# A change to a kernel

A Trainium2 kernel in Tile for eight cores. Each change is traced through the code before it is run; then its result is given, and at the end why.

## The inputs

From the reference program:

~~~python
kernel_name = 'mk_decoder_preln_d1_seqx_r4_139960'
~~~

The reference program's inputs, by name, type and shape, before any split over the cores:

~~~text
x: bfloat16 [8, 112, 512]
ctx_2048: bfloat16 [8, 375, 512]
L0_attn_W_K: bfloat16 [16, 128, 512]
L0_attn_W_Q: bfloat16 [16, 128, 512]
L0_attn_W_V: bfloat16 [16, 128, 512]
L0_attn_W_O: bfloat16 [512, 2048]
L0_xattn_Wq: bfloat16 [512, 512]
L0_xattn_Wk: bfloat16 [512, 512]
L0_xattn_Wv: bfloat16 [512, 512]
L0_ffn_gate_w: bfloat16 [8, 512]
L0_ffn_expert_gate: bfloat16 [8, 352, 512]
L0_ffn_expert_up: bfloat16 [8, 352, 512]
L0_ffn_expert_down: bfloat16 [8, 512, 352]
L0_ffn_shared_gate: bfloat16 [704, 512]
L0_ffn_shared_up: bfloat16 [704, 512]
L0_ffn_shared_down: bfloat16 [512, 704]
~~~

## The kernel

This version passes the check below. Parts that the changes do not touch are left out, as marked.

~~~python
from concourse import bass, mybir
from concourse.kernels.custom_comms.mesh import (
    tile_mesh_allgather_device,
    tile_mesh_alltoall_device,
)
from concourse.masks import make_identity
A = ("core_a", "core_b", "hbm")
BF = mybir.dt.bfloat16
F32 = mybir.dt.float32
U32 = mybir.dt.uint32
I32 = mybir.dt.int32
SEED = float(0x5F3759DF - 0x400000)
ACT = mybir.ActivationFunctionType
OP = mybir.AluOpType
AX = mybir.AxisListType
G8 = [list(range(8))]
PE_ = {mybir.EngineType.PE}
ALL3 = {mybir.EngineType.PE, mybir.EngineType.DVE, mybir.EngineType.Activation}
ALL4 = {mybir.EngineType.PE, mybir.EngineType.DVE, mybir.EngineType.Activation, mybir.EngineType.Pool}
T = 112
D = 512
M = 375
KT = 125
I = 352
CAP = 64
BOUND = 4.0
ISH = 88
NEG = -1.0e10 / 128.0**0.5
# ... lines 29 to 43 left out
def kernel(tc, ins, outs):
    nc = tc.nc
    V, S, P, TE = nc.vector, nc.scalar, nc.gpsimd, nc.tensor
    with tc.sbuf_pool(name="sb", bufs=1) as sb:
        def tl(shape, dt, name, tag=None, bufs=1):
            return sb.tile(shape, dt, name=name, tag=tag or name, bufs=bufs)
        n_ps = [0]
        cur = [None]
        def ptile(shape, dt, name, tag, bufs):
            n_ps[0] += 1
            return cur[0].tile(shape, dt, name=f"{name}_{n_ps[0]}", tag=tag, bufs=bufs)
        def pbk(shape, dt, name):
            return ptile(shape, dt, name, "bk", 8)
        n_st = [0]
        def st():
            n_st[0] += 1
            return f"s{n_st[0]}"
        n_ev = [0]
        def evac(out, in_, eng=None):
            if eng is None:
                eng = "v" if n_ev[0] % 2 == 0 else "s"
                n_ev[0] += 1
            if eng == "v":
                V.tensor_copy(out=out, in_=in_)
            else:
                S.copy(out=out, in_=in_)
        xb = tl([T, D], BF, "xb")
# ... lines 71 to 77 left out
        for i, k in enumerate(("q", "k", "v")):
            nc.sync.dma_start(out=xw_n[:, i, :], in_=ins[f"L0_xattn_W{k}"][:, :])
        ctx_n = tl([KT, 3, D], BF, "ctxn")
        nc.sync.dma_start(out=ctx_n[:], in_=ins["ctx_2048"][0].rearrange("(k p) d -> p k d", p=KT))
        wz = tl([128, D], BF, "wz")
        V.memset(wz[:].bitcast(F32), 0.0)
# ... lines 84 to 92 left out
        S.activation(out=warm[:], in_=warm[:], func=ACT.Exp)
        kpad = tl([KT, 3, 32, 32], BF, "kpad")
        V.memset(kpad[:].rearrange("p k h d -> p (k h d)").bitcast(F32), 0.0)
        V.memset(kpad[:, :, :, 16:17], 1.0)
        vaug = tl([KT, 3, 32, 32], BF, "vaug")
        S.mul(out=vaug[:].rearrange("p k h d -> p (k h d)").bitcast(F32), in_=warm[0:KT, :].to_broadcast([KT, 1536]), mul=0.0)
        def rsqrt(y, hx, tmp):
            return [
                lambda: V.tensor_scalar(out=y.bitcast(I32), in0=hx.bitcast(I32), scalar1=-0.5, scalar2=SEED, op0=OP.mult, op1=OP.add),
                lambda: V.tensor_tensor(out=tmp, in0=y, in1=y, op=OP.mult),
                lambda: V.tensor_tensor(out=tmp, in0=tmp, in1=hx, op=OP.mult),
                lambda: V.scalar_tensor_tensor(out=tmp, in0=tmp, scalar=5.0 / 3.0, in1=tmp, op0=OP.subtract, op1=OP.mult),
                lambda: V.scalar_tensor_tensor(out=y, in0=tmp, scalar=1.25, in1=y, op0=OP.add, op1=OP.mult),
            ]
        A2A, AG = {"rearrange": "R P S F -> S P R F"}, {"repeat": "R p f -> S p R f"}
        def exchange(outs, n, stream=None):
            return tc.collective(replica_groups=G8, shared_outs=outs, sems=n, stream=stream or st())
        def send(cc, i, out, in_, kind):
            cc.wait_inc(cc.sems[i], cc.remote_dma_broadcast_einops(out, in_, remote_sem=cc.sems[i], **kind), acquire=[out])
        def layernorm(src, name, st=None):
            if st is None:
                st = tl([T, 6], F32, f"st{name}")
                V.bn_stats(out=st[:], in_=src)
# ... lines 116 to 124 left out
        def transpose_tokens(xn, name):
            pt = pbk([128, 4, T], BF, f"pt{name}")
            for c in range(4):
                TE.transpose(pt[:, c, :], xn[:, c * 128:(c + 1) * 128], ident[0:T, 0:T])
            xt = tl([128, 4, T], BF, f"xt{name}")
            V.tensor_copy(out=xt[:], in_=pt[:])
            return xt
        with tc.psum_pool(name="ps1", bufs=1) as ps1:
            cur[0] = ps1
            with tc.manual_schedule(engines=ALL4):
                pw = pbk([128, 512], F32, "pwz")
                def warm_up(n, first=False, last=False):
                    for i in range(n):
                        TE.matmul(pw[:], lhsT=wz[:, 0:128], rhs=wz[:], start=first and i == 0, stop=last and i == n - 1)
# ... lines 139 to 147 left out
                def w_trans(i, eng):
                    pt = pbk([128, 4, 256], BF, "ptw")
                    for h in range(2):
                        for c in range(4):
                            TE.transpose(pt[:, c, h * 128:(h + 1) * 128], wqkv_n[i][:, h, c * 128:(c + 1) * 128], ident[:])
                    w = tl([128, 4, 256], BF, f"w{i}T")
                    evac(w[:], pt[:], eng)
                    wT.append(w)
# ... lines 156 to 159 left out
                w_trans(1, "v")
                pt = pbk([128, 3, 4, 64], BF, "ptx")
                for w in (1, 0, 2):
                    for c in range(4):
# ... lines 164 to 170 left out
                def late(t, first, src, gate):
                    P.tensor_copy(out=first, in_=gate)
                    nc.sync.dma_start(out=t, in_=src)
# ... lines 174 to 193 left out
                P.memset(ones[:], 1.0)
                nbound = tl([KT, 1], F32, "nbound")
                P.memset(nbound[:], -BOUND)
                iota8 = tl([T, 8], F32, "iota8")
# ... lines 198 to 203 left out
                def a_qk(h):
                    for w, dst, sc in ((wT[0], qT, 128.0**-0.5), (wT[1], kT, None)):
                        for half in range(2):
# ... lines 207 to 215 left out
                            o = dst[:, h, half * 448:half * 448 + 448]
                            if sc is None:
                                evac(o, pp[:], "sv"[half])
                            elif half == 0:
                                S.mul(out=o, in_=pp[:], mul=sc)
                            else:
                                V.tensor_scalar_mul(out=o, in0=pp[:], scalar1=sc)
                def a_v():
                    for bp in range(4):
                        pp = pbk([T, 512], F32, "pv")
                        for j in range(2):
                            for c in range(4):
                                TE.matmul(pp[:, j * 256:j * 256 + 256], lhsT=xnTv[:, bp * 2 + j, c, :], rhs=wT[2][:, c, :], start=c == 0, stop=c == 3)
                        evac(vtok[:, bp * 2:bp * 2 + 2, :, 0:128], pp[:].rearrange("p (b h f) -> p b h f", b=2, h=2), "sv"[bp % 2])
                def sl(g, j):
                    a = (g % 2) * 4 + j
                    return slice(a * T, a * T + T)
                pes, zns = {}, {}
                rcs = tl([T, 16], F32, "rcs")
                def a_s2(g):
                    h = g // 2
                    pST = pbk([T, 4, T], F32, "pST")
                    for j in range(4):
                        TE.matmul(pST[:, j, :], lhsT=kT[:, h, sl(g, j)], rhs=qT[:, h, sl(g, j)], start=True, stop=False)
                        TE.matmul(pST[:, j, :], lhsT=mask[:], rhs=ident[0:T, 0:T], start=False, stop=True)
                    pe = tl([T, 4, T], BF, f"pe{g}", tag="pe", bufs=4)
                    S.activation(out=pe[:], in_=pST[:], func=ACT.Exp)
                    pes[g] = pe
                def a_s3(g):
# ... lines 245 to 247 left out
                    for u in range(2):
# ... lines 249 to 253 left out
                        if u == 0:
                            V.tensor_tensor(out=zn[:, 0:2, :], in0=pz[:, :, 0:128], in1=rc.unsqueeze(2).to_broadcast([T, 2, 128]), op=OP.mult)
                        else:
                            for i in range(2):
                                S.mul(out=zn[:, 2 + i, :], in_=pz[:, i, 0:128], mul=rc[:, i:i + 1])
                def a_s4(g):
                    h = g // 2
                    pt = pbk([128, 4, T], BF, "ptz")
                    for j in range(4):
                        TE.transpose(pt[:, j, :], zns[g][:, j, :], ident[0:T, 0:T])
                    evac(zT[:, h, (g % 2) * 4:(g % 2) * 4 + 4, :], pt[:], "sv"[g % 2])
                a_qk(0)
                cT = tl([128, 4, 3, KT], BF, "cT")
                for k in range(3):
                    pt = pbk([128, 4, 128], BF, "ptc")
                    for c in range(4):
                        TE.transpose(pt[:, c, 0:KT], ctx_n[:, k, c * 128:(c + 1) * 128], ident[0:KT, 0:KT])
                    evac(cT[:, :, k, :], pt[:, :, 0:KT], "svs"[k])
                a_v()
                pt = pbk([128, 2, D], BF, "pto")
# ... lines 274 to 292 left out
                a_s3(1)
                kraw = tl([KT, 3, 32, 16], F32, "kraw", tag="xnT")
                sqk = tl([KT, 3, 32, 16], F32, "sqk")
                ssk = tl([KT, 3, 32], F32, "ssk")
                sskf = ssk[:].rearrange("p k h -> p (k h)")
                rk = tl([KT, 2, 96], F32, "rk")
                kTx = tl([128, 8, M], BF, "kTx")
                def kv_mm(k, w):
                    pp = pbk([KT, 512], F32, "pkv")
                    for c in range(4):
                        TE.matmul(pp[:].rearrange("p (r j) -> p r j", r=8), lhsT=cT[:, c, k, :], rhs=xwTv[:, :, 1 + w, c, :], start=c == 0, stop=c == 3)
                    return pp[:].rearrange("p (h d t) -> p h d t", h=16, t=2)
                def kv_out(k, w, kv, eng):
                    hs = slice(16 * w, 16 * w + 16)
                    evac(kraw[:, k, hs], kv[:, :, :, 0], eng)
                    evac(vaug[:, k, hs, 0:16], kv[:, :, :, 1], eng)
                def kv_proj(k):
                    kv_out(k, 0, kv_mm(k, 0), "s")
                    kv_out(k, 1, kv_mm(k, 1), "v")
                def k_square(k):
                    S.activation(out=sqk[:, k], in_=kraw[:, k], func=ACT.Square)
                def k_sum(k):
                    V.tensor_reduce(out=ssk[:, k, :], in_=sqk[:, k], axis=AX.X, op=OP.add)
                def k_norm(o):
                    y, hx, tmp = rk[:, 0, o], sskf[:, o], rk[:, 1, o]
                    V.tensor_scalar(out=hx, in0=hx, scalar1=16e-6, scalar2=0.5 / 2.25, op0=OP.add, op1=OP.mult)
                    return rsqrt(y, hx, tmp)
                def k_scale(k, h0, h1, eng=P):
                    eng.tensor_tensor(out=kpad[:, k, h0:h1, 0:16], in0=kraw[:, k, h0:h1], in1=rk[:, 0, k * 32 + h0:k * 32 + h1].unsqueeze(2).to_broadcast([KT, h1 - h0, 16]), op=OP.mult)
                def k_trans(k, g0, g1, pt=None):
                    pt = pbk([128, 8, 128], BF, "ptk") if pt is None else pt
                    for g in range(g0, g1):
                        TE.transpose(pt[:, g, 0:KT], kpad[:, k, 4 * g:4 * g + 4, :].rearrange("p h d -> p (h d)"), ident[0:KT, 0:KT])
                    return pt
                def k_move(k, g0, g1, eng, pt):
                    evac(kTx[:, g0:g1, k * KT:(k + 1) * KT], pt[:, g0:g1, 0:KT], eng)
            with exchange([zr[:]], 2, "z") as cc:
                with tc.manual_schedule(engines=ALL4):
# ... lines 331 to 362 left out
                            TE.transpose(pt_g[:, c, i, :], sg_n[:, i, c * 128:(c + 1) * 128], ident[0:ISH, 0:ISH])
                    sg_s = tl([128, 4 * 2 * ISH], BF, "sgs")
                    evac(sg_s[:], pt_g[:].rearrange("p c w j -> p (c w j)"), "v")
                    pt_d = pbk([ISH, D], BF, "ptsd")
                    for c in range(4):
                        TE.transpose(pt_d[:, c * 128:(c + 1) * 128], sd_n[:, c, :], ident[:])
                    sd_s = tl([ISH, D], BF, "sds")
                    kv11 = kv_mm(1, 1)
                    evac(sd_s[:], pt_d[:], "s")
                    pS = pbk([T, T], F32, "fS")
                    pST = pbk([T, T], F32, "fST")
                    pz = pbk([T, 129], F32, "fz")
                    pt = pbk([128, T], BF, "ftz")
                    kv20 = kv_mm(2, 0)
                    po = [pbk([T, 256], F32, "po") for _ in range(2)]
                    for a in range(2):
                        TE.matmul(po[a][:], lhsT=ident[0:T, 0:T], rhs=xb[:, 256 * a:256 * a + 256], start=True, stop=False)
                sbad_v = nc.values_load(sbad[0:1, 0:1], min_val=0, max_val=1)
                with tc.If(sbad_v > 0):
                    with tc.For_i(0, 8) as b:
                        fv = tl([T, 1, 2, 129], BF, "sfv")
                        nc.sync.dma_start(out=fv[:], in_=vtok[:, bass.ds(b, 1), :, :])
                        for h in range(2):
                            fq = tl([128, 1, T], BF, f"sfq{h}")
                            nc.sync.dma_start(out=fq[:], in_=qT[:, h:h + 1, bass.ds(b * T, T)])
                            fk = tl([128, 1, T], BF, f"sfk{h}")
                            nc.sync.dma_start(out=fk[:], in_=kT[:, h:h + 1, bass.ds(b * T, T)])
                            TE.matmul(pS[:], lhsT=fq[:, 0, :], rhs=fk[:, 0, :], start=True, stop=False)
                            TE.matmul(pS[:], lhsT=ident[0:T, 0:T], rhs=mask[:], start=False, stop=True)
                            ng = tl([T, 1], F32, f"sng{h}")
                            V.tensor_reduce(out=ng[:], in_=pS[:], axis=AX.X, op=OP.max, negate=True)
                            lm = tl([T, T], BF, f"slm{h}")
                            V.tensor_scalar(out=lm[:], in0=mask[:], scalar1=ng[:], scalar2=None, op0=OP.add)
                            TE.matmul(pST[:], lhsT=fk[:, 0, :], rhs=fq[:, 0, :], start=True, stop=False)
                            TE.matmul(pST[:], lhsT=lm[:], rhs=ident[0:T, 0:T], start=False, stop=True)
                            fpe = tl([T, T], BF, f"spe{h}")
                            S.activation(out=fpe[:], in_=pST[:], func=ACT.Exp)
                            TE.matmul(pz[:], lhsT=fpe[:], rhs=fv[:, 0, h, :], start=True, stop=True)
                            frc = tl([T, 1], F32, f"src{h}")
                            V.reciprocal(out=frc[:], in_=pz[:, 128:129])
                            fz = tl([T, 128], BF, f"sfz{h}")
                            V.tensor_scalar(out=fz[:], in0=pz[:, 0:128], scalar1=frc[:], scalar2=None, op0=OP.mult)
                            TE.transpose(pt[:], fz[:], ident[0:T, 0:T])
                            fzt = tl([128, 1, T], BF, f"szt{h}")
                            S.copy(out=fzt[:, 0, :], in_=pt[:])
                            nc.sync.dma_start(out=zT[:, h, bass.ds(b, 1), :], in_=fzt[:])
                with tc.manual_schedule(engines=ALL4):
                    for h in range(2):
                        send(cc, h, zr[:, h], zT[:, h], A2A)
            with tc.manual_schedule(engines=ALL4):
                sgT = tl([128, 8, 4 * 2 * ISH], BF, "sgT")
                tile_mesh_allgather_device(tc, sgT[:], sg_s[:], "R p f -> S p R f", replica_groups=G8, stream="z")
                sgTv = sgT[:].rearrange("p r (c w j) -> p r c w j", c=4, w=2)
                eg_n = tl([128, 2, 3, D], BF, "egn")
                me = nc.sync.partition_id()
                for i, k in enumerate(("gate", "up")):
                    w = ins[f"L0_ffn_expert_{k}"][bass.ds(me, 1), :, :]
                    late(eg_n[:, i, 0:2, :], eg_n[0:1, i, 0, 0:1], w[:, 0:256, :].rearrange("e (c p) d -> p (e c) d", p=128), zr[0:1, 1, 0, 0:1])
                    late(eg_n[0:96, i, 2, :], eg_n[0:1, i, 2, 0:1], w[:, 256:352, :].rearrange("e p d -> p (e d)"), zr[0:1, 1, 0, 0:1])
                ed_n = tl([128, 4, I], BF, "edn")
                late(ed_n[:], ed_n[0:1, 0, 0:1], ins["L0_ffn_expert_down"][bass.ds(me, 1), :, :].rearrange("e (c p) f -> p (e c) f", p=128), zr[0:1, 1, 0, 0:1])
                nm1 = tl([T, 1], F32, "nm1")
                V.tensor_scalar_mul(out=nm1[:], in0=mv1[:, 0:1], scalar1=-1.0)
                k_square(0)
                kv_out(1, 1, kv11, "v")
                kv_out(2, 0, kv20, "s")
                k_square(1)
                S.activation(out=sqk[:, 2, 0:16], in_=kraw[:, 2, 0:16], func=ACT.Square)
                k_sum(0)
                k_sum(1)
                V.tensor_reduce(out=ssk[:, 2, 0:16], in_=sqk[:, 2, 0:16], axis=AX.X, op=OP.add)
                for f in k_norm(slice(0, 80)):
                    f()
                k_scale(1, 0, 32)
                k_scale(2, 0, 16)
                x1 = tl([T, D], F32, "x1", tag="wQn")
                x1b = tl([T, D], BF, "x1b")
                xt2 = tl([128, 4, T], BF, "xt2")
                st2 = tl([T, 2, 6], F32, "st2")
                def out_proj(a, h):
                    for r in range(8):
                        TE.matmul(po[a][:], lhsT=zr[:, h, r, :], rhs=woTv[:, r, h, 256 * a:256 * a + 256], start=False, stop=h == 1 and r == 7)
                def x1_out(a):
                    ds_ = slice(256 * a, 256 * a + 256)
                    S.activation(out=x1b[:, ds_], in_=po[a][:], func=ACT.Identity, bias=nm1[:])
                    S.copy(out=x1[:, ds_], in_=po[a][:])
                def x1_trans(a):
                    pt = pbk([128, 2, T], BF, "pt2")
                    for c in range(2):
                        TE.transpose(pt[:, c, :], x1b[:, 256 * a + c * 128:256 * a + c * 128 + 128], ident[0:T, 0:T])
                    V.tensor_copy(out=xt2[:, 2 * a:2 * a + 2, :], in_=pt[:])
                    if a == 0:
                        k_scale(0, 0, 32, V)
                    V.bn_stats(out=st2[:, a, :], in_=x1b[:, 256 * a:256 * a + 256])
                def q_mm(u, cs):
                    for c in cs:
                        TE.matmul(pqb[u][:].rearrange("p (r j) -> p r j", r=4), lhsT=xt2[:, c, :], rhs=xwTv[:, 4 * u:4 * u + 4, 0, c, :], start=c == 0, stop=c == 3)
                out_proj(0, 0)
                out_proj(0, 1)
                out_proj(1, 0)
                x1_out(0)
                x1_trans(0)
                out_proj(1, 1)
                x1_out(1)
                pqb = [pbk([T, 256], F32, "pq") for _ in range(2)]
                pqs = [pq[:].rearrange("p (h d) -> p h d", h=16) for pq in pqb]
                pk0 = k_trans(0, 0, 8)
                x1_trans(1)
                q_mm(0, (0, 1))
                q_mm(1, (0, 1))
                q_mm(0, (2, 3))
                q_mm(1, (2, 3))
                k_move(0, 0, 8, "s", pk0)
                mv2 = tl([T, 2], F32, "mv2")
                V.bn_aggr(out=mv2[:], in_=st2[:].rearrange("p a f -> p (a f)"))
                e2 = tl([T, 1], F32, "e2")
                V.tensor_scalar(out=e2[:], in0=mv2[:, 1:2], scalar1=1e-5, scalar2=8e-6 / 36.0, op0=OP.add, op1=OP.mult)
                pk1 = k_trans(1, 0, 8)
                pk2 = k_trans(2, 0, 4)
                kv = kv_mm(2, 1)
                sq = tl([T, 32, 16], F32, "sqq", tag="wKn")
                ssq = tl([T, 32], F32, "ssq")
                rq = tl([T, 32], F32, "rq")
                rqt = tl([T, 32], F32, "rqt")
                qTx = tl([128, 8, T], BF, "qTx")
                def q_sum(u):
                    hs = slice(16 * u, 16 * u + 16)
                    V.tensor_reduce(out=ssq[:, hs], in_=sq[:, hs], axis=AX.X, op=OP.add)
                def q_norm(u):
                    hs = slice(16 * u, 16 * u + 16)
                    V.tensor_scalar(out=ssq[:, hs], in0=ssq[:, hs], scalar1=0.5 / 36.0, scalar2=e2[:], op0=OP.mult, op1=OP.add)
                    for f in rsqrt(rq[:, hs], ssq[:, hs], rqt[:, hs]):
                        f()
                    V.tensor_tensor(out=qpad[:, hs, 0:16], in0=pqs[u], in1=rq[:, hs].unsqueeze(2).to_broadcast([T, 16, 16]), op=OP.mult)
                def q_trans(u, pt):
                    for g in range(4):
                        TE.transpose(pt[:, g, :], qpad[:, 16 * u + 4 * g:16 * u + 4 * g + 4, :].rearrange("p h d -> p (h d)"), ident[0:T, 0:T])
                    return pt
                def q_move(u, pt):
                    evac(qTx[:, 4 * u:4 * u + 4, :], pt[:], "v")
                for u in range(2):
                    S.activation(out=sq[:, 16 * u:16 * u + 16], in_=pqs[u], func=ACT.Square)
                q_sum(0)
                q_norm(0)
                ptq = q_trans(0, pbk([128, 4, T], BF, "ptq"))
                q_sum(1)
                q_move(0, ptq)
                q_norm(1)
                sdT = tl([ISH, 8, D], BF, "sdT")
                tile_mesh_allgather_device(tc, sdT[:], sd_s[:], "R p f -> S p R f", replica_groups=G8, stream="z")
                k_move(1, 0, 8, "s", pk1)
                k_move(2, 0, 4, "s", pk2)
                kv_out(2, 1, kv, "s")
                x1c = tl([T, D], F32, "x1c", tag="won")
                P.tensor_scalar(out=x1c[:], in0=x1[:], scalar1=mv1[:, 0:1], scalar2=None, op0=OP.subtract)
        with tc.psum_pool(name="ps2", bufs=1, reuse_waits="tile") as ps2:
            cur[0] = ps2
            x2 = tl([T, D], F32, "x2", tag="wVn")
            st3 = tl([T, 2, 6], F32, "st3")
            def x_probs(kt_, q, bias, pe, u):
                pST = ptile([KT, 2, 512], F32, "xST", "xs", 2)
                for k in range(3):
                    for i2 in range(2):
                        i = 2 * u + i2
                        TE.matmul(pST[:, i2, k * T:(k + 1) * T], lhsT=kt_[32 * i:32 * i + 32, k * KT:(k + 1) * KT], rhs=q[32 * i:32 * i + 32, :], start=True, stop=True, tile_position=(32 * i, 0))
                S.activation(out=pe[:, 2 * u:2 * u + 2].rearrange("p i k t -> p i (k t)"), in_=pST[:, :, 0:3 * T], func=ACT.Exp, bias=bias)
            def x_values(va, pe):
                po = ptile([128, T], F32, "po", "po", 1)
                for k in range(3):
                    for i in range(4):
                        TE.matmul(po[32 * i:32 * i + 32, :], lhsT=va[:, k, i, :], rhs=pe[:, i, k, :], start=k == 0, stop=k == 2, tile_position=(0, 32 * i))
                ob = tl([128, T], BF, f"xob{n_ps[0]}", tag="xob", bufs=2)
                V.tensor_copy(out=ob[:], in_=po[:])
                return ob
            PIECE = ((0, 6), (6, 8))
            x2b = tl([T, D], BF, "x2b")
            def x_finish(n, pt):
                g0, g1 = PIECE[n]
                nh = 4 * (g1 - g0)
                ds_ = slice(g0 * 64, g1 * 64)
                p = pt[:, g0:g1, :].rearrange("p g (i d) -> p (g i) d", i=4)
                rc = tl([T, 24], F32, f"xrc{n}")
                at = tl([T, 24, 16], F32, f"xat{n}")
                af = at[:, 0:nh, :].rearrange("p h d -> p (h d)")
                eng = P if n == 0 else V
                return [
                    lambda: V.reciprocal(out=rc[:, 0:nh], in_=p[:, :, 16]),
                    lambda: V.tensor_tensor(out=at[:, 0:nh, :], in0=p[:, :, 0:16], in1=rc[:, 0:nh].unsqueeze(2).to_broadcast([T, nh, 16]), op=OP.mult),
                    lambda: V.tensor_tensor(out=x2b[:, ds_], in0=x1c[:, ds_], in1=af, op=OP.add),
                    lambda: eng.tensor_tensor(out=x2[:, ds_], in0=x1[:, ds_], in1=af, op=OP.add),
                    lambda: V.bn_stats(out=st3[:, n, :], in_=x2[:, ds_]),
                ]
            mv3 = tl([T, 2], F32, "mv3")
            rs3 = tl([T, 2], F32, "rs3")
            nmr = tl([T, 2], F32, "nmr")
            def ln3():
                V.bn_aggr(out=mv3[:], in_=st3[:].rearrange("p a f -> p (a f)"))
                V.tensor_scalar_add(out=rs3[:, 0:1], in0=mv3[:, 1:2], scalar1=1e-5)
                P.tensor_tensor(out=rs3[:, 1:2], in0=rs3[:, 0:1], in1=mhalf[:], op=OP.pow)
                P.tensor_scalar(out=nmr[:, 0:1], in0=mv3[:, 0:1], scalar1=rs3[:, 1:2], scalar2=-1.0, op0=OP.mult, op1=OP.mult)
            def route(pt, cs, xtr, eng):
                for c in cs:
                    TE.transpose(pt[:, c - cs[0], :], x2b[:, c * 128:(c + 1) * 128], ident[0:T, 0:T])
                evac(xtr[:, cs[0]:cs[-1] + 1, :], pt[:, 0:len(cs), :], eng)
            def route_mm(pl, xtr, cs):
                for c in cs:
                    for u in range(2):
                        TE.matmul(pl[:], lhsT=xtr[:, c, :], rhs=gwT[:, c, u, :], start=c == 0 and u == 0, stop=c == 3 and u == 1)
            CH = ((0, 128), (128, 128), (256, 96))
            egT = tl([128, 2, 4, I], BF, "egT")
            def eg_trans(i, cp):
                pt = pbk([128, 2, 512], BF, "pte") if cur[0] is not ps2 else ptile([128, 2, 2, 512], BF, "pte", "xs", 2)[:, 0]
                for cc in range(2):
                    c = cp * 2 + cc
                    for m, (o, n) in enumerate(CH):
                        TE.transpose(pt[:, cc, o:o + n], eg_n[0:n, i, m, c * 128:(c + 1) * 128], ident[0:n, 0:n])
                return pt
            def eg_evac(i, cp, pt):
                evac(egT[:, i, cp * 2:cp * 2 + 2, :], pt[:, :, 0:I], "s")
            ptx = ptile([T, 8, 128], BF, "ptx", "ptx", 1)
            xtr = tl([128, 4, T], BF, "xtr")
            with tc.manual_schedule(engines=ALL3):
                pes, obs = [], []
                def x_trans(g):
                    TE.transpose(ptx[:, g, :], obs[g][:], ident[:])
                def x_check():
                    pc = ptile([1, 2], F32, "pc", "fil", 1)
                    TE.matmul(pc[:], lhsT=ones[:], rhs=chk2[:], start=True, stop=True)
                    V.tensor_reduce(out=nok[:], in_=pc[:], axis=AX.X, op=OP.add)
                    V.tensor_scalar(out=xbad[:], in0=nok[:], scalar1=256.0, scalar2=None, op0=OP.not_equal)
                chk = tl([128, 2], F32, "chk")
                chk2 = tl([128, 2], BF, "chk2")
                V.memset(chk[:], 0.0)
                def x_norms(i):
                    y, hx, tmp, o = ((rk[:, 0, :], sskf, rk[:, 1, :], chk[0:KT, 0:1]), (rq[:], ssq[:], rqt[:], chk[0:T, 1:2]))[i]
                    V.scalar_tensor_tensor(out=tmp, in0=y, scalar=4.5, in1=y, op0=OP.mult, op1=OP.mult)
                    V.tensor_tensor(out=tmp, in0=tmp, in1=hx, op=OP.mult)
                    V.tensor_reduce(out=o, in_=tmp, axis=AX.X, op=OP.max)
                nok = tl([1, 1], F32, "nok")
                xbad = tl([1, 1], I32, "xbad")
                V.tensor_tensor(out=sqk[:, 2, 16:32], in0=kraw[:, 2, 16:32], in1=kraw[:, 2, 16:32], op=OP.mult)
                V.tensor_reduce(out=ssk[:, 2, 16:32], in_=sqk[:, 2, 16:32], axis=AX.X, op=OP.add)
                for g in range(8):
                    pes.append(tl([KT, 4, 3, T], BF, f"xpe{g}", tag="xpe", bufs=3))
                    x_probs(kTx[:, g, :], qTx[:, g, :], nbound[:], pes[g], 0)
                    if g >= 2:
                        x_trans(g - 2)
                    if g == 2:
                        q_move(1, q_trans(1, ptile([128, 4, T], BF, "ptq", "fil", 1)))
                    if g == 3:
                        k_move(2, 4, 8, "v", k_trans(2, 4, 8, ptile([128, 8, 128], BF, "ptk", "fil", 1)))
                    if g == 7:
                        fin0 = x_finish(0, ptx)
                        fin0[0]()
                        fin0[1]()
                    x_probs(kTx[:, g, :], qTx[:, g, :], nbound[:], pes[g], 1)
                    if g >= 1:
                        obs.append(x_values(vaug[:, :, 4 * g - 4:4 * g, :], pes[g - 1]))
                    if g == 1:
                        for f in k_norm(slice(80, 96)):
                            f()
                        k_scale(2, 16, 32, V)
                    if g == 4:
                        x_norms(0)
                    if g == 5:
                        x_norms(1)
                        V.tensor_scalar(out=chk2[:], in0=chk[:], scalar1=1.02, scalar2=None, op0=OP.is_le)
                    if g == 6:
                        x_check()
                fin0[2]()
                fin0[3]()
                x_trans(6)
                obs.append(x_values(vaug[:, :, 28:32, :], pes[7]))
                fin1 = x_finish(1, ptx)
                route(ptile([128, 3, T], BF, "ptr", "fil", 1), (0, 1, 2), xtr, "s")
                x_trans(7)
                fin0[4]()
                for f in fin1[0:3]:
                    f()
                eg_evac(0, 0, eg_trans(0, 0))
                eg_evac(0, 1, eg_trans(0, 1))
                route(ptile([128, 1, T], BF, "ptr", "po", 1), (3,), xtr, "v")
                fin1[3]()
                fin1[4]()
                ln3()
                pl = ptile([T, 8], F32, "pl", "fil", 1)
                route_mm(pl, xtr, range(4))
            xbad_v = nc.values_load(xbad[0:1, 0:1], min_val=0, max_val=1)
            with tc.If(xbad_v > 0):
                att = tl([T, 32, 16], F32, "att", tag="xnT")
                with tc.For_i(0, 8) as g:
                    fq = tl([128, 1, T], BF, "fq")
                    nc.sync.dma_start(out=fq[:], in_=qTx[:, bass.ds(g, 1), :])
                    fk = tl([128, 1, M], BF, "fk")
                    nc.sync.dma_start(out=fk[:], in_=kTx[:, bass.ds(g, 1), :])
                    fv = tl([KT, 3, 4, 32], BF, "fv")
                    nc.sync.dma_start(out=fv[:], in_=vaug[:, :, bass.ds(g * 4, 4), :])
                    fp = tl([T, 4, 32], BF, "fp")
                    nc.sync.dma_start(out=fp[:], in_=qpad[:, bass.ds(g * 4, 4), :])
                    for u in range(2):
                        pS = ptile([T, 2, 512], F32, "xS", "xs", 2)
                        for i2 in range(2):
                            i = u * 2 + i2
                            TE.matmul(pS[:, i2, 0:M], lhsT=fq[32 * i:32 * i + 32, 0, :], rhs=fk[32 * i:32 * i + 32, 0, :], start=True, stop=True, tile_position=(32 * i, 0))
                        V.tensor_reduce(out=fp[:, 2 * u:2 * u + 2, 16:17], in_=pS[:, :, 0:M], axis=AX.X, op=OP.max, negate=True)
                    pq2 = ptile([128, T], BF, "ptq2", "po", 1)
                    TE.transpose(pq2[:], fp[:].rearrange("p h d -> p (h d)"), ident[0:T, 0:T])
                    q2 = tl([128, T], BF, "q2")
                    S.copy(out=q2[:], in_=pq2[:])
                    pe = tl([KT, 4, 3, T], BF, "fpe", tag="xpe", bufs=3)
                    for u in range(2):
                        x_probs(fk[:, 0, :], q2, 0.0, pe, u)
                    pty = ptile([T, 4, 32], BF, "pty", "po", 1)
                    TE.transpose(pty[:].rearrange("p i d -> p (i d)"), x_values(fv[:], pe)[:], ident[:])
                    frc = tl([T, 4], F32, "frc")
                    V.reciprocal(out=frc[:], in_=pty[:, :, 16])
                    fa = tl([T, 4, 16], F32, "fa")
                    V.tensor_tensor(out=fa[:], in0=pty[:, :, 0:16], in1=frc[:].unsqueeze(2).to_broadcast([T, 4, 16]), op=OP.mult)
                    nc.sync.dma_start(out=att[:, bass.ds(g * 4, 4), :], in_=fa[:])
                V.tensor_tensor(out=x2[:], in0=x1[:], in1=att[:].rearrange("p h d -> p (h d)"), op=OP.add)
                V.tensor_tensor(out=x2b[:], in0=x1c[:], in1=att[:].rearrange("p h d -> p (h d)"), op=OP.add)
                for c in range(4):
                    route(ptile([128, 1, T], BF, "ptr", "po", 1), (c,), xtr, "v")
                route_mm(pl, xtr, range(4))
                for n, (g0, g1) in enumerate(PIECE):
                    V.bn_stats(out=st3[:, n, :], in_=x2[:, g0 * 64:g1 * 64])
                ln3()
            with tc.manual_schedule(engines=ALL3):
                m8 = tl([T, 8], F32, "m8")
                V.max(out=m8[:], in_=pl[:])
                sel = tl([T, 8], BF, "sel")
                V.tensor_scalar(out=sel[:], in0=pl[:], scalar1=m8[:, 1:2], scalar2=None, op0=OP.is_ge)
                i8 = tl([T, 8], U32, "i8")
                V.max_index(out=i8[:], in_max=m8[:], in_values=pl[:])
        with tc.psum_pool(name="ps3", bufs=1, reuse_waits="tile") as ps3:
            cur[0] = ps3
            with tc.manual_schedule(engines=ALL4):
                edT = tl([128, 3, D], BF, "edT")
                def ed_trans(m):
                    o, n = CH[m]
                    pt = pbk([128, D], BF, "pted")
                    for c in range(4):
                        TE.transpose(pt[0:n, c * 128:(c + 1) * 128], ed_n[:, c, o:o + n], ident[:])
                    return pt
                xn3 = tl([T, D], BF, "xn3")
                xn3_act = lambda: S.activation(out=xn3[:], in_=x2[:], func=ACT.Identity, bias=nmr[:, 0:1], scale=rs3[:, 1:2])
                pe10 = eg_trans(1, 0)
                eg_evac(1, 0, pe10)
                xn3_act()
                pw = pbk([128, 512], F32, "ppos")
                pp = pw[0:T, 0:8]
                warm_up(2, first=True, last=True)
                TE.matmul(pp, lhsT=tri[:], rhs=sel[:], start=True, stop=True)
                for m in range(2):
                    evac(edT[:, m, :], ed_trans(m)[:], "s")
                pt3 = pbk([128, 4, T], BF, "pt3")
                for c in range(4):
                    TE.transpose(pt3[:, c, :], xn3[:, c * 128:(c + 1) * 128], ident[0:T, 0:T])
                pds = [pbk([128, 512], F32, "pd") for _ in range(4)]
                slot = tl([T, 8], F32, "slot")
                V.tensor_tensor(out=slot[:], in0=pp, in1=sel[:], op=OP.mult)
                put = tl([T, 8, CAP], BF, "put")
                V.tensor_tensor(out=put[:], in0=iotas[:].unsqueeze(1).to_broadcast([T, 8, CAP]), in1=slot[:].unsqueeze(2).to_broadcast([T, 8, CAP]), op=OP.is_equal)
                V.tensor_scalar(out=nmr[:, 1:2], in0=m8[:, 0:1], scalar1=rs3[:, 1:2], scalar2=-1.0, op0=OP.mult, op1=OP.mult)
                ex = tl([T, 8], F32, "ex")
                den = tl([T, 1], F32, "den")
                S.activation(out=ex[:], in_=m8[:], func=ACT.Exp, bias=nmr[:, 1:2], scale=rs3[:, 1:2], accum_out=den[:])
                hsh = [tl([ISH, 4, T], BF, f"hsh{q}") for q in range(2)]
                shg = {}
                def shared_up(q, js):
                    if q not in shg:
                        shg[q] = [pbk([ISH, 448], F32, "psg") for _ in range(2)]
                    for j in js:
                        r = q * 4 + j
                        for w in range(2):
                            for c in range(4):
                                TE.matmul(shg[q][w][:, j * T:(j + 1) * T], lhsT=sgTv[:, r, c, w, :], rhs=xt3[:, c, :], start=c == 0, stop=c == 3)
                def shared_silu(q):
                    si = tl([ISH, 448], BF, f"ssi{q}")
                    S.activation(out=si[:], in_=shg[q][0][:], func=ACT.Silu)
                    return si
                def shared_mul(q, si):
                    V.tensor_tensor(out=hsh[q][:].rearrange("p r t -> p (r t)"), in0=shg[q][1][:], in1=si[:], op=OP.mult)
                xt3 = tl([128, 4, T], BF, "xt3")
                V.tensor_copy(out=xt3[:], in_=pt3[:])
                xs = tl([128, 2, 8, 2, CAP], BF, "xs", tag="zr")
                xr = tl([128, 2, 8, 2 * CAP], BF, "xr", tag="zT")
                with exchange([xr[:]], 2) as cc:
                    for c in range(4):
                        TE.matmul(pds[c][:], lhsT=xn3[:, c * 128:(c + 1) * 128], rhs=put[:].rearrange("p e s -> p (e s)"), start=True, stop=True)
                        evac(xs[:, c // 2, :, c % 2, :], pds[c][:].rearrange("p (e s) -> p e s", e=8), "vsvs"[c])
                        if c % 2:
                            send(cc, c // 2, xr[:, c // 2], xs[:, c // 2].rearrange("p e c s -> p e (c s)"), A2A)
                    eg_evac(1, 1, eg_trans(1, 1))
                    evac(edT[0:96, 2, :], ed_trans(2)[0:96, :], "s")
                xrv = xr[:].rearrange("p a r (c s) -> p r a c s", c=2)
                i8f = tl([T, 8], F32, "i8f")
                V.tensor_copy(out=i8f[:], in_=i8[:])
                hot0 = tl([T, 8], F32, "hot0")
                V.tensor_scalar(out=hot0[:], in0=iota8[:], scalar1=i8f[:, 0:1], scalar2=None, op0=OP.is_equal)
                rd = tl([T, 1], F32, "rd")
                V.reciprocal(out=rd[:], in_=den[:])
                pr = tl([T, 2], F32, "pr")
                V.tensor_scalar_mul(out=pr[:], in0=ex[:, 0:2], scalar1=rd[:])
                s2 = tl([T, 1], F32, "s2")
                V.tensor_scalar(out=s2[:], in0=pr[:, 0:1], scalar1=pr[:, 1:2], scalar2=1e-20, op0=OP.add, op1=OP.add)
                rs2 = tl([T, 1], F32, "rs2")
                V.reciprocal(out=rs2[:], in_=s2[:])
                wts = tl([T, 2], F32, "wts")
                V.tensor_scalar_mul(out=wts[:], in0=pr[:], scalar1=rs2[:])
                c0 = tl([T, 8], F32, "c0")
                V.tensor_scalar_mul(out=c0[:], in0=hot0[:], scalar1=wts[:, 0:1])
                c1 = tl([T, 8], F32, "c1")
                V.tensor_scalar(out=c1[:], in0=iota8[:], scalar1=i8f[:, 1:2], scalar2=wts[:, 1:2], op0=OP.is_equal, op1=OP.mult)
                cmb = tl([T, 8], F32, "cmb")
                V.tensor_tensor(out=cmb[:], in0=c0[:], in1=c1[:], op=OP.add)
                over = tl([T, 8], BF, "over")
                V.tensor_scalar(out=over[:], in0=slot[:], scalar1=float(CAP), scalar2=None, op0=OP.is_gt)
                wov = tl([T, 8], F32, "wov")
                V.tensor_tensor(out=wov[:], in0=cmb[:], in1=over[:], op=OP.mult)
                putw = tl([T, 8, 2, CAP], BF, "putw", tag="vtok")
                for u in range(2):
                    P.tensor_tensor(out=putw[:, :, u, :], in0=put[:], in1=cmb[:].unsqueeze(2).to_broadcast([T, 8, CAP]), op=OP.mult)
                shared_up(0, range(4))
                shared_mul(0, shared_silu(0))
                hT = tl([128, 3, 8 * CAP], BF, "hT", tag="cT")
                for m, (o, n) in enumerate(CH):
                    pg = [pbk([128, 512], F32, "peg") for w in range(2)]
                    for w in range(2):
                        for c in range(4):
                            TE.matmul(pg[w][0:n, :].rearrange("p (r s) -> p r s", r=8), lhsT=egT[:, w, c, o:o + n], rhs=xrv[:, :, c // 2, c % 2, :], start=c == 0, stop=c == 3)
                    si = tl([128, 512], BF, f"esi{m}", tag="esi", bufs=2)
                    S.activation(out=si[0:n, :], in_=pg[0][0:n, :], func=ACT.Silu)
                    V.tensor_tensor(out=hT[0:n, m, :], in0=pg[1][0:n, :], in1=si[0:n, :], op=OP.mult)
                    if m == 1:
                        pt = pbk([128, 8, T], BF, "ptw")
                        for e in range(8):
                            TE.transpose(pt[:, e, :], putw[:, e].rearrange("p u s -> p (u s)"), ident[0:T, 0:T])
                        gat = tl([128, 8, T], BF, "gat")
                        evac(gat[:], pt[:], "s")
                        po8 = pbk([1, 8], F32, "po8")
                        TE.matmul(po8[:], lhsT=ones[0:T, :], rhs=over[:], start=True, stop=True)
                        nov = tl([1, 1], F32, "nov")
                        V.tensor_reduce(out=nov[:], in_=po8[:], axis=AX.X, op=OP.add)
                        novi = tl([1, 1], I32, "novi")
                        V.tensor_scalar(out=novi[:], in0=nov[:], scalar1=0.5, scalar2=None, op0=OP.is_gt)
                        nove = tl([1, 16], I32, "nove")
                        V.tensor_scalar(out=nove[:, 0:8], in0=po8[:], scalar1=0.5, scalar2=None, op0=OP.is_gt)
                y = tl([128, 2, 8, 128], BF, "y", tag="qT")
                yr = tl([128, 2, 8, 128], BF, "yr", tag="kT")
                pys = [[pbk([128, 4, 128], F32, "py") for _ in range(2)] for _ in range(2)]
                def down(c, ms):
                    for m in ms:
                        o, n = CH[m]
                        for r in range(8):
                            for dh in range(2):
                                d0 = c * 256 + dh * 128
                                TE.matmul(pys[c][r // 4][64 * dh:64 * dh + 64, r % 4, :], lhsT=hT[0:n, m, r * CAP:(r + 1) * CAP], rhs=edT[0:n, m, d0:d0 + 128], start=m == 0 and r % 4 == 0, stop=m == 2 and r % 4 == 3, tile_position=(0, 64 * dh))
                def y_send(cc, c):
                    evac(y[:, c, 0:4, :], pys[c][0][:], "v")
                    evac(y[:, c, 4:8, :], pys[c][1][:], "s")
                    send(cc, c, yr[:, c], y[:, c], A2A)
# ... lines 825 to 836 left out
                    def shared_down(c, q):
                        for dh in range(2):
                            d0 = c * 256 + dh * 128
                            for r in range(4):
                                TE.matmul(pf[c][dh][:], lhsT=hsh[q][:, r, :], rhs=sdT[:, 4 * q + r, d0:d0 + 128], start=q == 0 and r == 0, stop=q == 1 and r == 3)
# ... lines 842 to 905 left out
~~~

## The check

Each version is built for the chip and then run in the instruction-level simulator with its race detector on. The run must end, and the outputs must be finite and agree with the reference within bounds. A version can fail by a data race, a semaphore race, a deadlock, NaN or inf, wrong values, a read of memory that it has not written, or a refusal by the build. The simulator fills memory that was never written with NaN and refuses most reads of bytes that still belong to an earlier tile. Tile gives a tile its slot at its first write; tiles of one tag take their slots in the order in which the code first writes them, while other ready work may be reordered; a deadlock over slots is found when the kernel is built.

## Change 1, to the kernel above

~~~diff
--- before.py
+++ after.py
@@ -520,7 +520,7 @@
             x2 = tl([T, D], F32, "x2", tag="wVn")
             st3 = tl([T, 2, 6], F32, "st3")
             def x_probs(kt_, q, bias, pe, u):
-                pST = ptile([KT, 2, 512], F32, "xST", "xs", 2)
+                pST = ptile([KT, 2, 512], F32, "xST", "xs", 3)
                 for k in range(3):
                     for i2 in range(2):
                         i = 2 * u + i2
@@ -571,7 +571,7 @@
             CH = ((0, 128), (128, 128), (256, 96))
             egT = tl([128, 2, 4, I], BF, "egT")
             def eg_trans(i, cp):
-                pt = pbk([128, 2, 512], BF, "pte") if cur[0] is not ps2 else ptile([128, 2, 2, 512], BF, "pte", "xs", 2)[:, 0]
+                pt = pbk([128, 2, 512], BF, "pte") if cur[0] is not ps2 else ptile([128, 2, 2, 512], BF, "pte", "xs", 3)[:, 0]
                 for cc in range(2):
                     c = cp * 2 + cc
                     for m, (o, n) in enumerate(CH):
@@ -586,7 +586,7 @@
                 def x_trans(g):
                     TE.transpose(ptx[:, g, :], obs[g][:], ident[:])
                 def x_check():
-                    pc = ptile([1, 2], F32, "pc", "fil", 1)
+                    pc = ptile([1, 2], F32, "pc", "po", 1)
                     TE.matmul(pc[:], lhsT=ones[:], rhs=chk2[:], start=True, stop=True)
                     V.tensor_reduce(out=nok[:], in_=pc[:], axis=AX.X, op=OP.add)
                     V.tensor_scalar(out=xbad[:], in0=nok[:], scalar1=256.0, scalar2=None, op0=OP.not_equal)
@@ -608,9 +608,9 @@
                     if g >= 2:
                         x_trans(g - 2)
                     if g == 2:
-                        q_move(1, q_trans(1, ptile([128, 4, T], BF, "ptq", "fil", 1)))
+                        q_move(1, q_trans(1, ptile([128, 4, T], BF, "ptq", "po", 1)))
                     if g == 3:
-                        k_move(2, 4, 8, "v", k_trans(2, 4, 8, ptile([128, 8, 128], BF, "ptk", "fil", 1)))
+                        k_move(2, 4, 8, "v", k_trans(2, 4, 8, ptile([128, 8, 128], BF, "ptk", "po", 1)))
                     if g == 7:
                         fin0 = x_finish(0, ptx)
                         fin0[0]()
@@ -634,7 +634,7 @@
                 x_trans(6)
                 obs.append(x_values(vaug[:, :, 28:32, :], pes[7]))
                 fin1 = x_finish(1, ptx)
-                route(ptile([128, 3, T], BF, "ptr", "fil", 1), (0, 1, 2), xtr, "s")
+                route(ptile([128, 4, 512], BF, "ptr", "xs", 3)[:, 0:3, 0:T], (0, 1, 2), xtr, "s")
                 x_trans(7)
                 fin0[4]()
                 for f in fin1[0:3]:
@@ -645,7 +645,7 @@
                 fin1[3]()
                 fin1[4]()
                 ln3()
-                pl = ptile([T, 8], F32, "pl", "fil", 1)
+                pl = ptile([T, 512], F32, "pl", "ptx", 1)[:, 0:8]
                 route_mm(pl, xtr, range(4))
             xbad_v = nc.values_load(xbad[0:1, 0:1], min_val=0, max_val=1)
             with tc.If(xbad_v > 0):
@@ -660,7 +660,7 @@
                     fp = tl([T, 4, 32], BF, "fp")
                     nc.sync.dma_start(out=fp[:], in_=qpad[:, bass.ds(g * 4, 4), :])
                     for u in range(2):
-                        pS = ptile([T, 2, 512], F32, "xS", "xs", 2)
+                        pS = ptile([T, 2, 512], F32, "xS", "xs", 3)
                         for i2 in range(2):
                             i = u * 2 + i2
                             TE.matmul(pS[:, i2, 0:M], lhsT=fq[32 * i:32 * i + 32, 0, :], rhs=fk[32 * i:32 * i + 32, 0, :], start=True, stop=True, tile_position=(32 * i, 0))
~~~

### Trace

1. The diff, hunk by hunk.
   - `x_probs`: tag `xs` goes from 2 to 3 buffers, tile `[KT, 2, 512]` F32.
   - `eg_trans`: its ps2 branch names `xs` with 3.
   - `x_check`: `pc` moves from tag `fil` to `po`.
   - The g == 2 `ptq` and the g == 3 `ptk` move from `fil` to `po`.
   - `route` for c = 0, 1, 2: the tile becomes `[128, 4, 512]` BF in `xs`, viewed `[:, 0:3, 0:T]`.
   - `pl` becomes `[T, 512]` F32 in tag `ptx`, viewed `[:, 0:8]`.
   - `xS` in the fallback: `xs` with 3.

2. Does ps2 still fit? One `xs` tile has 2 x 512 x 4 = 4096 bytes per partition, so two banks; `pte` (2 x 2 x 512 x 2) and the new `ptr` (4 x 512 x 2) are also 4096. Three buffers take 6 banks. `po` holds at most `ptk`, 8 x 128 x 2 = 2048 bytes, one bank. `ptx` has 8 x 128 x 2 = 2048 and `pl` 512 x 4 = 2048, one bank. The sum is 6 + 1 + 1 = 8 banks, exactly the eight of 2 KiB that the Trainium skill's PSUM page gives. No printed user of `fil` remains: `pc`, `ptq`, `ptk`, `ptr` and `pl` all moved. Every `xs` site says 3 and every `po` site says 1. It fits without slack.

3. Does rotation through three `xs` slots upset the row tiles? Tiles go (g0,u0) slot 0, (g0,u1) slot 1, (g1,u0) slot 2, (g1,u1) slot 0, and so on; (g7,u0) is tile 14 in slot 2 and (g7,u1) tile 15 in slot 0. Within one tile `i2` picks the bank, so the row tiles `32 * i` of one u write different banks. Formerly a bank always saw one row tile; now slot 0 takes i = 0 and 1, then i = 2 and 3. Can two row tiles write one bank at once? The later tile takes the slot only after the Exp that reads the former has released it, and that Exp waits for all former matmuls. The writes are therefore separated by a completed read.

4. Single slot `po`, first trips. At g = 1, `x_values(..., pes[0])` writes `po`, and `V.tensor_copy(out=ob[:], in_=po[:])` empties it. At g = 2, PE issues x_probs u = 0, then `x_trans(0)`, then the `ptq` transposes, which wait for that copy. `q_move(1, ...)` runs on Vector after the copy, `k_norm` and `k_scale` of g = 1. Then u = 1 and `x_values(pes[1])`, which waits for `q_move`. Could Vector stand in front of something that PE cannot yet provide? Vector order is copy 0, k_norm, k_scale, q_move, copy 1; PE order is values 0, ptq, values 1. Each wait points backwards, so there is no cycle.

5. `po`, middle and last trips. At g = 3, `k_trans(2, 4, 8, ...)` waits for copy 1, reads `kpad` scaled at g = 1, and `k_move` reads just the columns 4:8, 0:KT that were written. `kTx` for groups 4 to 7 is thus complete before x_probs(4). At g = 6, values 5 and copy 5 precede `pc`; its two Vector readers `nok` and `xbad` need `chk2`, made at g = 5. The `V.tensor_reduce` reading `pc` precedes values 6 at g = 7. After the loop: values 7, copy 7, then the one-column `ptr` for c = 3. All waits again point backwards. The tighter slot costs time, not order.

6. Accumulation state in the `po` bank. `x_values` sets `start=k == 0` for each i, in its own 32-partition quadrant, so the first matmul clears that quadrant's bits whatever `ptk` or `pc` left there. The skill's PSUM page makes the zero region bank x quadrant, so the four interleaved groups do not clear each other. No foreign tile enters between k = 0 and k = 2, because the slot is held.

7. The new `ptr` in `xs`. Row c begins at c x 1024 bytes: c = 0 and 1 in the first bank, c = 2 in the second. Each transpose writes 112 BF elements, even in number and on a 4-byte boundary. `evac` reads `pt[:, 0:len(cs), :]`, thus 3 x 112 elements through the view, all written; the unwritten part 112:512 is never read. The read spans two banks, as the Exp over `pST[:, :, 0:3 * T]` does, with Scalar as the engine in both. The sequence is tile 14 in slot 2, 15 in slot 0, `ptr` in slot 1, `pte` in 2 and 0. Slot 1 last held (g6,u1), whose Exp precedes everything here. `x2b` columns 0:384 come from `fin0[2]`, called before. Scalar order is Exp (7,1), evac of `ptr`, then the two `eg_evac`; no cycle.

8. `pl` in the slot of `ptx`. Is any read of `ptx` still to come when `pl` is first written? Readers are the first two lambdas of `fin0` and of `fin1`. `fin0[0]` and `fin0[1]` run at g = 7, and `for f in fin1[0:3]` runs before `route_mm`. `fin1[3]` and `fin1[4]` read `af`, `x1` and `x2`, in SBUF. Hence `ptx` is free once Vector finishes `fin1[1]`, and `route_mm` itself needs `xtr` column 3, whose Vector evac comes after that. PE does not wait on a later instruction.

9. Could `x_trans(6)` or `x_trans(7)`, which write `ptx` late, fall after `pl`? Both are printed before `fin1[0:3]`, which read groups 6 and 7. The fallback block uses `pty` and `ptq2`, not `ptx`. In that block `route_mm(pl, ...)` rewrites `pl` with `start` on its first matmul. Later `V.max`, `is_ge` and `max_index` read only `pl[:]`, eight columns. The first matmul's `start` clears the bank, so old transposed data cannot be added.

10. Pool boundaries. ps2 now covers all eight banks, and both ps1 and ps3 hand over through tile waits. ps1's last readers (`q_norm(1)`, the `k_move` calls, `kv_out(2, 1, kv, "s")`) stand before every ps2 write on their queues. ps3's first tiles may wait for `i8`, whose Vector instruction depends on no ps3 work. No cycle is formed there.

11. Fallback `xS` and `xST` share three slots; per trip there are four such tiles, each read by `V.tensor_reduce` or by an Exp before reuse. The `po` order there is unchanged: `ptq2`, then `x_values`, then `pty` at its first write.

12. Forecast: nothing found fails. The riskiest new access is `pl` taking the bank of `ptx`; `for f in fin1[0:3]` before `route_mm` closes it. Remaining doubt is the exact fill of eight banks and the builder's treatment of it.

Verdict before the run: it passes the check (chance of passing: 88 in 100).

### Result

The version passed the check.

## Why change 1 passed

A near version deadlocked:

~~~text
concourse.bass_interp.DeadlockException: Deadlock detected!
Tile xS_96_1277 (needed by I-1257, BassTileLoopBlock from kernel.py::653) is waiting for a slot of tag 'xs' of pool 'ps2' (bufs=3); only 1 of that tag's slots is held (by pl_95_1231), but this control-flow block can't start until as many are free as its body uses.
If the tiles on a line above must be live at the same time, raise bufs= for their tag or give some of them another tag.
Core 0 deadlocked waiting for tile slot xS_96_1277 (space=PSUM, bytes=524288, tag=Some("xs_ps2_875")) in instruction I-1257
[cut]
~~~

From that version to this one:

~~~diff
--- before.py
+++ after.py
@@ -646,5 +646,5 @@
                 fin1[4]()
                 ln3()
-                pl = ptile([T, 2, 512], F32, "pl", "xs", 3)[:, 0, 0:8]
+                pl = ptile([T, 512], F32, "pl", "ptx", 1)[:, 0:8]
                 route_mm(pl, xtr, range(4))
             xbad_v = nc.values_load(xbad[0:1, 0:1], min_val=0, max_val=1)
~~~

The easiest place to break was the new home of `pl`. It is written by `route_mm(pl, xtr, range(4))` before `with tc.If(xbad_v > 0)`, written again inside that block, and read afterwards by `V.max(out=m8[:], in_=pl[:])`, so its slot stays held across `with tc.For_i(0, 8) as g`.

The loop body takes two `xS` and two `xST` tiles per trip from tag `xs`, which has 3 slots. The near version put `pl` in `xs`. Its message says that 1 slot is held by `pl_95_1231` and that the loop block "can't start until as many are free as its body uses". Two were free and that was too few, so the body counts for all three. `pl` is not released until after the block, so the build stops.

The rule comes from the message. Here `pl = ptile([T, 512], F32, "pl", "ptx", 1)[:, 0:8]` uses a tag that the loop body never names. The kernel before the change was protected likewise: its `pl` had tag `fil`, also unused in the loop. The old `ptx` tile is finished by then, because `for f in fin1[0:3]` holds its last reads and precedes `route_mm`. The `po` tile before the loop is already evacuated.

On a chip. No chip run of this version is shown, and a pass in the simulator leaves that open.

The trace in hindsight. Steps 8 and 9 decided it: `ptx` is dead before `pl`, and the fallback does not use that tag. The block-entry rule was not tested: step 11 counts four `xs` tiles per trip on three slots, correctly, but asks only about reuse between them, not what a tile held across the block would do.

Step 5 is false in "its two Vector readers `nok` and `xbad`": only the `V.tensor_reduce` into `nok` reads `pc`; the `xbad` line reads `nok`.

Step 10 shows no order with "stand before every ps2 write on their queues": those readers run on Vector and Scalar, while the printed PSUM writes of ps2 are TensorE's, so a tile wait, not queue order, must separate them.

The pass settles step 12's doubt about filling eight banks.

To carry over. When a change moves a tile that lives across a control-flow block to another tag, check whether the block's body takes slots of that tag, and whether enough stay free at entry.
